# A change to a kernel

A Trainium2 kernel in raw Bass. Each change is traced through the code before it is run; then its result is given, and at the end why.

## The inputs

The reference program's inputs, by name, type and shape:

~~~text
x: float32 [6250, 128]
src: int32 [200000]
dst: int32 [200000]
edge_attr_64: float32 [200000, 64]
edge_type_8: int32 [200000]
edge_weight: float32 [200000]
L0_gnn_W: float32 [128, 128]
L0_gnn_b: float32 [128]
L1_gnn_node_proj_w: float32 [128, 128]
L1_gnn_node_proj_b: float32 [128]
L1_gnn_edge_W: float32 [2, 8, 128, 128]
L1_gnn_edge_b: float32 [2, 8, 128]
L1_gnn_gru_wih: float32 [2, 384, 128]
L1_gnn_gru_whh: float32 [2, 384, 128]
L1_gnn_gru_bih: float32 [2, 384]
L1_gnn_gru_bhh: float32 [2, 384]
L1_gnn_out_w: float32 [128, 128]
L1_gnn_out_b: float32 [128]
L2_gnn_W: float32 [8, 128, 16]
L2_gnn_a: float32 [8, 32, 1]
L2_gnn_ln_gamma: float32 [128]
L2_gnn_ln_beta: float32 [128]
L3_gnn_global_state: float32 [64]
L3_gnn_Wm1: float32 [128, 256]
L3_gnn_bm1: float32 [128]
L3_gnn_Wm2: float32 [128, 128]
L3_gnn_bm2: float32 [128]
L3_gnn_Wu1: float32 [128, 320]
L3_gnn_bu1: float32 [128]
L3_gnn_Wu2: float32 [128, 128]
L3_gnn_bu2: float32 [128]
L3_gnn_ln_g: float32 [128]
L3_gnn_ln_b: float32 [128]
~~~

## The kernel

This version passes the check below. Parts that the changes do not touch are left out, as marked.

~~~python
from contextlib import ExitStack
import concourse.bass as bass
from concourse import mybir
F32 = mybir.dt.float32
BF16 = mybir.dt.bfloat16
I32 = mybir.dt.int32
U8 = mybir.dt.uint8
U32 = mybir.dt.uint32
ALU = mybir.AluOpType
ACT = mybir.ActivationFunctionType
AX = mybir.AxisListType.X
ds = bass.ds
P = 128
D = 128
N = 6250
E = 200000
NT = -(-N // P)
NPAD = NT * P
NLAST = N - (NT - 1) * P
TC = 7
NCH = NT // TC
CW = TC * P
GC = 14
GE = GC * P
NG = -(-E // GE)
SL = 4
FS = 2
# ... lines 28 to 33 left out
KCAP = -(-(NG * NT) // P) * P
KT = KCAP // P
# ... lines 36 to 42 left out
NTP = NT + 1
# ... lines 44 to 49 stand in the diff
QP = -(-NT // 4)
QC = NP * QP
TU = [3, 3, 3, 4]
CAP = 32
OVK = 3
# ... lines 55 to 60 stand in the diff
NW = 39
NCOL = 50
class Chain:
    def __init__(self, eng, sem, per_turn=0, turn=0):
        self.eng, self.sem, self.n, self.base = eng, sem, 0, turn * per_turn
    def step(self, ins):
        ins.then_inc(self.sem, 1)
        self.n += 1
        self.eng.wait_ge(self.sem, self.base + self.n)
def passed(eng, tick):
    eng.sem_inc(tick, 1)
def over(ap, n):
    return ap.unsqueeze(2).to_broadcast([ap.shape[0], ap.shape[1], n])
def rows(ap, n):
    return ap.unsqueeze(1).to_broadcast([ap.shape[0], n, ap.shape[1]])
def build(nc, x, xT, src, dst, edge_type, edge_weight, edge_attr, wpack, mats, rowpack, colpack, out):
    V = nc.vector
    def dram(name, shape, dt=F32):
        return nc.dram_tensor(name, shape, dt, kind="Internal").ap()
    items_d = dram("items_d", [KCAP + P, 4], I32)
    src_d = dram("src_d", [P, NG * GC], I32)
# ... lines 82 to 86 left out
    slott_d = dram("slott_d", [NT, QC, P], BF16)
    att_d = dram("att_d", [NPAD, 2 * H])
# ... lines 89 to 94 stand in the diff
    rec_d = dram("rec_d", [P, 2, NTP * NT], BF16)
    slot_d = dram("slot_d", [NTP, 2, NT, P], BF16)
    exb_d = dram("exb_d", [NTP, P, NT * H])
    exf_d = [dram(f"exf_d{a}", [KCAP, P, GC * H // 2]) for a in range(2)]
    def sb(ctx, name, shape, dt=F32):
        return ctx.enter_context(nc.sbuf_tensor(name, shape, dt))
    def ps(ctx, name, shape):
        return ctx.enter_context(nc.psum_tensor(name, shape, F32))
    in_stage = []
    def sems(prefix, names):
        made = [nc.alloc_semaphore(name=f"{prefix}_{n}") for n in names.split()]
        in_stage.extend(made)
        return made
# ... lines 108 to 111 left out
    with ExitStack() as whole:
        tick = whole.enter_context(nc.semaphore("tick"))
        X = sb(whole, "X", [P, NPAD])
        HB = sb(whole, "HB", [P, NPAD])
        acc = sb(whole, "acc", [P, ACCW])
        dstI = sb(whole, "dstI", [P, NG * GC], I32)
        iota_row = sb(whole, "iota_row", [P, P])
        iota_col = sb(whole, "iota_col", [P, 1])
# ... lines 120 to 133 left out
        turns_to = sb(whole, "turns_to", [1, 2 * (NCH + 1)], I32)
        turns_o = sb(whole, "turns_o", [1, NCH + 1], I32)
        turns_t = sb(whole, "turns_t", [1, NCH + 1], I32)
# ... lines 137 to 144 left out
        S = sb(whole, "S", [P, NT, 2 * H])
# ... lines 146 to 153 left out
        wt_early = sb(early, "wt_early", [P, W_HEADS * P])
        KEY0 = sb(early, "KEY0", [P, NG * GC])
# ... lines 156 to 158 left out
        first = parts.enter_context(ExitStack())
        wgt = sb(first, "wgt", [P, NG * GC])
        def W(i, n=1):
            return wt_early[:, i * P:(i + n) * P] if i < W_HEADS else wt_late[:, (i - W_HEADS) * P:(i - W_HEADS + n) * P]
        with ExitStack() as ctx:
# ... lines 164 to 169 left out
            cols = sb(ctx, "cols", [P, NCOL])
# ... lines 171 to 174 left out
            with nc.Block() as block:
                @block.sync
                def _(sp):
# ... lines 178 to 183 left out
                    sp.dma_start(cols[:], colpack).then_inc(small_in, 16)
                    sp.dma_start(wall[:], mats[:, D:2 * D]).then_inc(small_in, 16)
# ... lines 186 to 192 stand in the diff
                    sp.dma_start(wgt_d, wgt[:]).then_inc(stored, 16)
# ... lines 194 to 198 left out
                def _(pool):
# ... lines 200 to 210 left out
                    own.step(nc.gpsimd.tensor_tensor(out=wr3, in0=wr3, in1=FLD[:, :, 3, :], op=ALU.subtract))
# ... lines 212 to 218 stand in the diff
                    pe.matmul(sps[:, 256:384], vecs[0:ED, 0, :], W(W_U1G)[0:ED, :], start=True, stop=True)
                    pe.matmul(sps[:, 384:512], vecs[:, 1, :], W(W_U1A), start=True, stop=True).then_inc(mini, 1)
# ... lines 221 to 443 left out
        with ExitStack() as ctx:
# ... lines 445 to 468 left out
            OHd = sb(ctx, "prep_OHd", [P, 2, GC, P], BF16)
            iob = sb(ctx, "prep_iob", [P, P], BF16)
# ... lines 471 to 477 stand in the diff
# ... lines 478 to 482 left out
            item_ready = sems("prep", " ".join(f"item_ready{s}" for s in range(SL)))
            zeroed, posted, hotd, hot_key, scaled, wdone, prefix_ready, prefix_free, hot_rank, place_ready, place_free = sems(
                "prep", "zeroed posted hotd hot_key scaled wdone prefix_ready prefix_free hot_rank place_ready place_free")
            product, done, chain, final, turned, dsq, rooted, tidy, scaled_rows, filled, copied, cleared, over_ready = sems(
# ... lines 487 to 506 stand in the diff
                    for q0, q1 in zip(cut, cut[1:]):
                        sp.wait_ge(copied, q1)
                        t0, t1 = q0 * TQ, q1 * TQ
                        if q1 == NTQ:
                            sp.wait_ge(cleared, 1)
# ... lines 512 to 518 stand in the diff
                    pool.wait_ge(zeroed, 1)
                    n = pool.value_load(turns_to[0:1, NCH:NCH + 1], min_val=1, max_val=KCAP // SL)
                    with pool.Fori(0, n) as i:
                        for s in range(SL):
# ... lines 523 to 542 left out
# ... lines 543 to 552 stand in the diff
# ... lines 553 to 556 left out
                            for c in range(GC):
# ... lines 558 to 564 stand in the diff
                        act.copy(TB[:, t0:t1].rearrange("j i f r -> j (i f r)"),
# ... lines 566 to 571 left out
                def _(dve):
# ... lines 573 to 581 left out
                    own.step(V.tensor_tensor(out=lower[:], in0=over(iota_row[:, 0:GC], GC), in1=rows(iota_row[:, 0:GC], GC),
# ... lines 583 to 588 stand in the diff
# ... lines 589 to 598 left out
                    def key_hot(k, s, own):
# ... lines 600 to 608 left out
                        V.tensor_tensor(out=halves(OJ[:, par]), in0=pairs(key2[:], BK), in1=same_rows(iob[:, 0:BK], BK),
                                        op=ALU.is_equal).then_inc(hot_key, 1)
                        own.step(V.tensor_tensor(out=twin[:], in0=over(key2[:, :, 0], GC), in1=rows(key2[:, :, 0], GC),
# ... lines 612 to 617 stand in the diff
                        return (dve.value_load(itm[0:1, s, 2:3], min_val=0, max_val=NG - 1),
# ... lines 619 to 704 left out
# ... lines 705 to 710 stand in the diff
# ... lines 711 to 730 left out
                def _(pe):
# ... lines 732 to 756 left out
                    def degrees(k, s):
                        par = s % 2
                        pe.wait_ge(hotd, k + 3)
                        pe.wait_ge(done, k + 3)
# ... lines 761 to 766 stand in the diff
# ... lines 767 to 771 left out
                    n = pe.value_load(turns_to[0:1, NCH:NCH + 1], min_val=1, max_val=KCAP // SL)
# ... lines 773 to 783 stand in the diff
# ... lines 784 to 796 left out
        with ExitStack() as ctx:
# ... lines 798 to 825 left out
            PS = ps(ctx, "ty_PS", [P, 8, 512])
# ... lines 827 to 833 left out
            with nc.Block() as block:
# ... lines 835 to 847 stand in the diff
                              allow_small_or_imprecise_dtypes=True).then_inc(iotas, 1)
# ... lines 849 to 1013 left out
        def turns_between(eng, ends, c, body, free):
            with eng.If(ends[c] < ends[c + 1]):
                with eng.Fori(ends[c], ends[c + 1]) as i:
# ... lines 1017 to 1024 stand in the diff
                G = sb(ctx, f"{name}_G", [P, sl, GC, D])
# ... lines 1026 to 1031 left out
                PS = ps(ctx, f"{name}_PS", [P, 8, 512])
# ... lines 1033 to 1041 left out
                gathered = [sems(name, " ".join(f"gathered{s}_{h}" for h in range(len(steps)))) for s in range(sl)]
# ... lines 1043 to 1049 stand in the diff
                    typ = sb(ctx, f"{name}_typ", [P, NG * GC], I32)
# ... lines 1051 to 1055 left out
                    wgt = sb(ctx, f"{name}_wgt", [P, NG * GC])
# ... lines 1057 to 1063 stand in the diff
                    attr_in = sems(name, " ".join(f"attr_in{s}" for s in range(sl)))
                    ep_ready, summed = sems(name, "ep_ready summed")
                run = stage(ctx, name, PS, buf, st, acc_ready, done)
                with nc.Block() as block:
                    @block.sync
                    def _(sp):
# ... lines 1070 to 1076 stand in the diff
                        if typed is not None:
# ... lines 1078 to 1140 left out
                    @block.vector
# ... lines 1142 to 1148 stand in the diff
                        dve.wait_ge(idx_in, 16)
                        dve.wait_ge(nxt_in, 16)
                        for s in range(sl):
                            pick(s)
# ... lines 1153 to 1163 stand in the diff
                            g = [None] * sl
# ... lines 1165 to 1234 left out
                    def _(pe):
# ... lines 1236 to 1289 left out
                        else:
                            with pe.Fori(0, NCH) as c:
                                turns(pe, to, c, items)
                                pe.wait_ge(acc_ready, c + 1)
# ... lines 1294 to 1300 stand in the diff
                if gcn:
# ... lines 1302 to 1313 stand in the diff
                U = len(HU)
# ... lines 1315 to 1317 left out
                ex_in = sems(name, "ex_in0 ex_in1")
# ... lines 1319 to 1324 stand in the diff
                        if gcn:
                            for c in range(NCH):
# ... lines 1327 to 1332 stand in the diff
                                sp.wait_ge(scaled, c + 1)
                                sp.dma_start(heads_d[c * CW:(c + 1) * CW].rearrange("(t p) f -> p t f", p=P),
                                             tiles3(HB[:, c * CW:(c + 1) * CW])).then_inc(stored, 16)
                        def load(n, ip):
# ... lines 1337 to 1343 stand in the diff
# ... lines 1344 to 1352 left out
                        load(NT // 2, 0)
# ... lines 1354 to 1360 stand in the diff
                            sp.wait_ge(back, 16)
# ... lines 1362 to 1367 stand in the diff
                    @block.vector
                    def _(dve):
# ... lines 1370 to 1372 left out
# ... lines 1373 to 1379 stand in the diff
# ... lines 1380 to 1399 left out
                        def target_hot(n, v):
# ... lines 1401 to 1403 left out
                            V.tensor_tensor(out=hd[:, par, 0:nb], in0=over(recd[:, ds(n * (2 * NT) + (ip * NT + at), nb)], P),
                                            in1=rows(iota1[:], nb), op=ALU.is_equal).then_inc(hotD, 1)
# ... lines 1406 to 1416 stand in the diff
# ... lines 1417 to 1440 left out
                    def _(act):
                        act.sem_inc(taken, 1)
                        for a in range(3):
                            for c in range(NCH):
# ... lines 1445 to 1456 stand in the diff
# ... lines 1457 to 1466 left out
# ... lines 1467 to 1478 stand in the diff
# ... lines 1479 to 1488 left out
        def typed_pass(name, l):
            with ExitStack() as ctx:
# ... lines 1491 to 1500 left out
                Gov = sb(ctx, f"{name}_Gov", [P, D])
# ... lines 1502 to 1507 stand in the diff
                recv_in, iotas, setup, part, rest, hotT, hotD, got, evA, evD, added, paired, taken_a, formed, taken, ov_in, ov_hot = sems(
# ... lines 1509 to 1517 left out
                with nc.Block() as block:
                    @block.sync
                    def _(sp):
# ... lines 1521 to 1524 left out
                        def load(i, h):
# ... lines 1526 to 1539 stand in the diff
                                  allow_small_or_imprecise_dtypes=True).then_inc(iotas, 1)
                        for i in range(NT):
                            pool.wait_ge(paired, i * NP + 1)
# ... lines 1543 to 1549 stand in the diff
# ... lines 1550 to 1586 left out
                        def take(i, v):
                            n, par = TU[v % len(TU)], v % 2
                            w = 512 if n > 3 else 3 * P
                            dve.wait_ge(got, i * U + v + 3)
                            dve.wait_ge(added, i * U + v + 1)
                            V.tensor_copy(Gb[:, par, 2, 0:w], GP[:, 3 * par + 2, 0:w]).then_inc(evD, 1)
# ... lines 1593 to 1619 left out
                        def take(i, v):
                            n, par = TU[v % len(TU)], v % 2
                            w = 512 if n > 3 else 3 * P
                            act.wait_ge(got, i * U + v + 3)
                            act.wait_ge(added, i * U + v + 1)
                            act.copy(Gb[:, par, 0:2, 0:w], GP[:, 3 * par:3 * par + 2, 0:w]).then_inc(evA, 1)
# ... lines 1626 to 1714 left out
            def load(self, sp):
                pass
            def sync(self, sp):
                pass
        def banks(PS, b, n=CW):
            return PS[:, b:b + 2].rearrange("p a n -> p (a n)")[:, 0:n]
        HW_ = CW // 2
        def row_writer(ctx, name, l, PS, node_tile, bank=0):
# ... lines 1723 to 1749 left out
                def sync(self, sp):
                    for s in range(2):
                        sp.wait_ge(stored[s], (NCH * per[s] + 1) * 16)
            return RowWriter()
        def gcn_end(ctx, name, PS, buf, st, acc_ready, done):
            st_, r, sq, xT = buf
            ap_, tp, hp = banks(PS, 0), banks(PS, 2), PS[:, 2:4, 0:HW_]
            staged, turned, nchain, var_ready, rooted, normed, xturned, xcopied, hprod, hready = sems(
# ... lines 1758 to 1765 stand in the diff
                        sp.dma_start(X[:, at], x[:, at]).then_inc(x_in[c], 16)
# ... lines 1767 to 1894 left out
        def ggnn_end(ctx, name, PS, buf, st, acc_ready, done):
            r, sq, xT, hs = buf
            op_, tp, xp, sp_ = banks(PS, 0), banks(PS, 2), banks(PS, 4), PS[:, 6, 0:TC * 2 * H]
# ... lines 1898 to 1904 stand in the diff
# ... lines 1905 to 1915 left out
                def vector(self, dve, c):
                    gru.vector(dve, c)
                    STEPS = 4 + NORM_STEPS
# ... lines 1919 to 1924 stand in the diff
                    dve.sem_inc(normed, 1)
# ... lines 1926 to 2009 left out
                def sync(self, sp):
                    for c in range(NCH):
                        sp.wait_ge(kept, c + 1)
                        sp.dma_start(msg_d[c * CW:(c + 1) * CW].rearrange("(t p) f -> p t f", p=P),
                                     tiles3(HB[:, c * CW:(c + 1) * CW])).then_inc(stored, 16)
                    sp.wait_ge(stored, 16 * NCH)
# ... lines 2016 to 2062 left out
                def sync(self, sp):
                    for c in range(NCH):
                        sp.wait_ge(done, c + 1)
                        full = min((c + 1) * CW, NPAD - P)
                        sp.dma_start(out[c * CW:full].rearrange("(t p) f -> p t f", p=P),
                                     tiles3(X[:, c * CW:full])).then_inc(stored, 16)
                    sp.dma_start(out[NPAD - P:N], X[0:NLAST, NPAD - P:]).then_inc(stored, 16)
                    sp.wait_ge(stored, 16 * (NCH + 1))
# ... lines 2071 to 2073 left out
        for l, stage in enumerate((ggnn_next, ggnn_end)):
# ... lines 2075 to 2078 left out
        recD = sb(gat, "recD", [P, NTP * NT], BF16)
# ... lines 2080 to 2183 left out
                        def load(n, ip):
                            sp.wait_ge(hotT, n * W2 + (ip + 1) * U)
                            sp.dma_start(rowsb[:, ip].rearrange("p f n -> p (f n)"),
                                         slot_d[ds(n * 2 + ip, 1)].rearrange("i f j r -> i (f j r)").to_broadcast([P, 2 * NB])
                                         ).then_inc(rows_in[ip], 16)
# ... lines 2189 to 2584 left out
# ... lines 2585 to 2592 stand in the diff
# ... lines 2593 to 2602 left out
    attr = np.zeros((NG * GE, ED), f32)
# ... lines 2604 to 2660 left out
~~~

## The check

Each version is built for the chip and then run in the instruction-level simulator with its race detector on. The run must end, and the outputs must be finite and agree with the reference within bounds. A version can fail by a data race, a semaphore race, a deadlock, NaN or inf, wrong values, a read of memory that it has not written, or a refusal by the build. The simulator fills memory that was never written with NaN and refuses most reads of bytes that still belong to an earlier tile. The race detector takes semaphore waits and drains, with what follows from them, as order. Queue order serves between TensorE's matmuls and transposes, except in the row-tile case below; on another engine it does not order a compute instruction's write after an earlier compute instruction's read, whatever the distance. It also counts as data races, when nothing orders them, two engines on one PSUM bank and 32-partition quadrant, reads included; two matmuls from different row tiles of one tiling mode into one bank and quadrant; and two Pool instructions in which different Q7 cores both read or both write the same 16 partitions, the cores being counted from each operand's start partition. A wait on an engine's compute instruction covers its earlier compute instructions. Most reads of SBUF or PSUM bytes last written under another tensor's name are refused, padding included.

## Change 1, to the kernel above

~~~diff
--- before.py
+++ after.py
@@ -44,6 +44,8 @@
 NB = NT * P
 BK = 2 * NT
 MISS = 100000.0
+NSLOT = NT * NT * P
+ETC = NG * GC // (2 * NT)
 AU = [17, 16, 16]
 HU = [12, 12, 12, 13]
 NP = T_PAIRS = 4
@@ -55,6 +57,7 @@
 TB_I = 7
 TBC = TB_I * NT
 assert sum(TU) == QP and NT == 7 * TB_I
+assert NG * GC == 2 * NT * ETC
 assert NT == NCH * TC and NG <= P and GC % 2 == 0
 W_PROJ, W_EDGE, W_IH, W_HH, W_OUT, W_HEADS, W_M1X, W_M1E, W_M1G, W_U1X, W_U1A, W_U1G, W_U2 = (
     0, 1, 17, 23, 29, 30, 31, 32, 34, 35, 36, 37, 38)
@@ -89,6 +92,11 @@
     sj_d = dram("sj_d", [ACCW, 6 * H], BF16)
     heads_d = dram("heads_d", [NPAD, D])
     msg_d = dram("msg_d", [NPAD, D])
+    x1_d = dram("x1_d", [P, NPAD])
+    si_d = dram("si_d", [P, NG * GC], I32)
+    et_d = dram("et_d", [P, NG * GC, D])
+    es_d = dram("es_d", [NSLOT + NG * GE, D])
+    es_tiles = es_d[0:NSLOT].rearrange("(i r j) f -> i r (j f)", r=P, j=NT)
     dst2_d = dram("dst2_d", [NG, GE], I32)
     dst2p_d = dram("dst2p_d", [P, NG * GC], I32)
     wgt_d = dram("wgt_d", [P, NG * GC])
@@ -186,7 +194,6 @@
                     sp.dma_start(bias[:, 0:10, :].rearrange("p a n -> p (a n)"), rowpack.to_broadcast([P, 10 * D])).then_inc(small_in, 16)
                     sp.dma_start(wm2[:], mats[:, 2 * D:3 * D]).then_inc(w_in, 16)
                     sp.dma_start(wt_late[:], wpack[:, W_HEADS * P:NW * P]).then_inc(w_in, 16)
-                    sp.dma_start(wt_early[:], wpack[:, 0:W_HEADS * P]).then_inc(w_in, 16)
                     sp.wait_ge(src_in, 16)
                     sp.dma_start(src_d, srcI[:]).then_inc(stored, 16)
                     sp.wait_ge(wgt_in, 16)
@@ -212,7 +219,7 @@
                     own.step(nc.gpsimd.tensor_copy(FLD[:, :, 4, :], wr3))
                 @block.tensor
                 def _(pe):
-                    pe.wait_ge(w_in, 16 * 3)
+                    pe.wait_ge(w_in, 16 * 2)
                     pe.wait_ge(made, 2)
                     pe.matmul(sps[:, 0:16], W(W_HEADS), cols[:, 32:32 + 2 * H], start=True, stop=True)
                     pe.matmul(sps[:, 128:256], vecs[0:ED, 0, :], W(W_M1G)[0:ED, :], start=True, stop=True)
@@ -471,7 +478,14 @@
             flag = sb(ctx, "prep_flag", [1, 1])
             tmore = sb(ctx, "prep_tmore", [1, NCH + 1])
             zero = sb(ctx, "prep_zero", [P, P], BF16)
+            attrs = wt_early[:, 0:2 * GC // 2 * P].rearrange("p (b q n) -> p b q n", b=2, n=P)
+            terms = wt_early[:, 2 * GC // 2 * P:][:, 0:GC * D]
+            spare_rows = wt_early[:, 0:NG * GC]
+            SIF = OHr[:].rearrange("p a c n -> p (a c n)").bitcast(F32)[:, 0:NG * GC]
+            SI = OHd[:].rearrange("p a c n -> p (a c n)").bitcast(I32)[:, 0:NG * GC]
+            ET_STEPS = [(0, 2), (2, 4), (4, 6), (6, GC // 2)]
             PS = ps(ctx, "prep_PS", [P, 8, 512])
+            tbank = [PS[:, 2, :], PS[:, 7, :]]
             prefix, total = PS[:, 0, 0:BK], PS[:, 1, 0:BK]
             tps = PS[:, 2, 0:NT * 4].rearrange("p (t w) -> p t w", w=4)
             over_all = PS[0:1, 7, 0:1]
@@ -487,20 +501,50 @@
                 "prep", "product done chain final turned dsq rooted tidy scaled_rows filled copied cleared over_ready")
             totalled, slots_out, begun, taken = sems("prep", "totalled slots_out begun taken")
             fields_blank, ends_out, cleaned = sems("prep", "fields_blank ends_out cleaned")
-            KEY_STEPS, RANK_STEPS, ADD_STEPS = 5, 8, 2
+            attr_in = sems("prep", "attr_in0 attr_in1")
+            terms_out = sems("prep", "terms_out0 terms_out1")
+            term_ready, term_taken, terms_done, spares, si_ready = sems("prep", "term_ready term_taken terms_done spares si_ready")
+            KEY_STEPS, RANK_STEPS, ADD_STEPS = 6, 8, 2
             STEPS = KEY_STEPS + RANK_STEPS + ADD_STEPS
             with nc.Block() as block:
                 @block.sync
                 def _(sp):
                     n = sp.value_load(turns_to[0:1, NCH:NCH + 1], min_val=1, max_val=KCAP // SL)
                     sp.wait_ge(zeroed, 1)
-                    with sp.Fori(0, n) as i:
+                    def group(s):
+                        passed(sp, tick)
+                        return sp.value_load(itm[0:1, s % SL, 2:3], min_val=0, max_val=NG - 1)
+                    def store_terms(k, s, h):
+                        cols = (GC - 6) if h == 0 else 6
+                        sp.wait_ge(term_taken, k * 4 + 2 * h + 12)
+                        sp.wait_ge(terms_out[h], k * 16 + 48)
+                        sp.dma_start(et_d[:, ds(group(s) * GC + h * (GC - 6), cols), :].rearrange("p c f -> p (c f)"),
+                                     terms[:, h * (GC - 6) * D:(h * (GC - 6) + cols) * D]).then_inc(terms_out[h], 16)
+                    def turn(i, begun):
                         for s in range(SL):
-                            sp.wait_ge(done, i * SL + s + 1)
-                            sp.dma_start(itm[:, s, :], items_d[ds(i * SL + s, 1), :].to_broadcast([P, 4])
+                            k = i * SL + s
+                            sp.wait_ge(done, k + 1)
+                            sp.dma_start(itm[:, s, :], items_d[ds(k, 1), :].to_broadcast([P, 4])
                                          ).then_inc(item_ready[s], 16)
+                            if begun or s >= 2:
+                                store_terms(k - 2, s - 2, 1)
+                            sp.wait_ge(item_ready[s], i * 16 + 16)
+                            sp.dma_start(attrs[:, s % 2].rearrange("p q n -> p (q n)"),
+                                         edge_attr[ds(group(s), 1)].rearrange("a p n -> (a p) n")).then_inc(attr_in[s % 2], 16)
+                            if begun or s >= 1:
+                                store_terms(k - 1, s - 1, 0)
+                    turn(0, False)
+                    with sp.Fori(1, n) as i:
+                        turn(i, True)
+                    store_terms(n * SL - 2, SL - 2, 1)
+                    store_terms(n * SL - 1, SL - 1, 0)
+                    store_terms(n * SL - 1, SL - 1, 1)
+                    for h in range(2):
+                        sp.wait_ge(terms_out[h], n * (16 * SL) + 48)
                     sp.wait_ge(final, 1)
                     sp.dma_start(tf_d, RECS[:, 0:2, :]).then_inc(ends_out, 16)
+                    sp.wait_ge(si_ready, 1)
+                    sp.dma_start(si_d, SI).then_inc(slots_out, 16)
                     sp.wait_ge(cleaned, 1)
                     sp.dma_start(rec_d, RECS[:, 0:2, :]).then_inc(slots_out, 16)
                     cut = [0, 5, 10, NTQ]
@@ -512,7 +556,7 @@
                             t1 = NTP
                         for f in range(2):
                             sp.dma_start(slot_d[t0:t1, f].rearrange("i j r -> j i r"), TB[:, t0:t1, f, :]).then_inc(slots_out, 16)
-                    sp.wait_ge(slots_out, 7 * 16)
+                    sp.wait_ge(slots_out, 8 * 16)
                 @block.gpsimd
                 def _(pool):
                     nc.gpsimd.memset(OJF[:], 0.0).then_inc(fields_blank, 1)
@@ -543,10 +587,19 @@
                             nc.gpsimd.tensor_copy(wm[:, par, 0:3], fg[:, 2:5, :]).then_inc(posted, 1)
                             pool.wait_ge(posted, k + 1)
                             passed(pool, tick)
+                    pool.wait_ge(terms_done, 1)
+                    pool.iota(spare_rows, [[P, NG * GC]], base=NSLOT, channel_multiplier=1,
+                              allow_small_or_imprecise_dtypes=True).then_inc(spares, 1)
                 @block.scalar
                 def _(act):
                     act.wait_ge(zeroed, 1)
                     act.wait_ge(fields_blank, 1)
+                    def take_terms(k, h):
+                        act.wait_ge(terms_out[h], k * 16 + 48)
+                        for st in (2 * h, 2 * h + 1):
+                            a, b = ET_STEPS[st]
+                            act.wait_ge(term_ready, k * 4 + st + 1)
+                            act.copy(terms[:, a * 2 * D:b * 2 * D], tbank[st % 2][:, 0:(b - a) * 2 * D]).then_inc(term_taken, 1)
                     n = act.value_load(turns_to[0:1, NCH:NCH + 1], min_val=1, max_val=KCAP // SL)
                     with act.Fori(0, n) as i:
                         for s in range(SL):
@@ -558,7 +611,13 @@
                                 for f in range(2):
                                     ins = act.activation(OJF[:, par, c, f, :], OJ[:, par, c, :], ACT.Copy,
                                                          scale=fld[:, par, f, c:c + 1])
+                                if c == 4:
+                                    take_terms(k, 0)
                             ins.then_inc(scaled, 1)
+                            take_terms(k, 1)
+                    act.wait_ge(term_taken, n * (4 * SL) + 10)
+                    passed(act, tick)
+                    act.sem_inc(terms_done, 1)
                     for q in range(NTQ):
                         t0, t1 = q * TQ, min((q + 1) * TQ, NT)
                         act.wait_ge(filled, q + 1)
@@ -583,6 +642,9 @@
                                              op=ALU.is_gt))
                     own.step(V.memset(zero[:], 0.0))
                     dve.sem_inc(zeroed, 1)
+                    dve.sem_inc(term_taken, 10)
+                    for h in range(2):
+                        dve.sem_inc(terms_out[h], 48)
                     dve.sem_inc(done, 2)
                     dve.sem_inc(hot_key, 2)
                     dve.sem_inc(scaled, 2)
@@ -612,6 +674,8 @@
                                                  op=ALU.is_equal))
                         own.step(V.tensor_tensor(out=twin[:], in0=twin[:], in1=lower[:], op=ALU.mult))
                         own.step(V.tensor_reduce(within[:, par], twin[:], AX, ALU.add))
+                        own.step(V.scalar_tensor_tensor(out=within[:, par], in0=win[:], scalar=0.0, in1=within[:, par],
+                                                        op0=ALU.is_equal, op1=ALU.mult))
                         assert own.n - n0 == KEY_STEPS
                     def places(s):
                         passed(dve, tick)
@@ -705,6 +769,14 @@
                     own.step(V.tensor_reduce(nsum[:], RK[:], AX, ALU.max))
                     own.step(V.tensor_scalar(nsum[:], nsum[:], float(P), None, ALU.is_ge))
                     dve.sem_inc(over_ready, 1)
+                    own.step(V.tensor_single_scalar(SI, dstI[:], 7, op=ALU.arith_shift_right))
+                    own.step(V.scalar_tensor_tensor(out=SIF, in0=SI, scalar=float(P - 1), in1=RK[:], op0=ALU.mult, op1=ALU.add))
+                    own.step(V.scalar_tensor_tensor(out=SIF, in0=SIF, scalar=float(NT), in1=KEY0[:], op0=ALU.mult, op1=ALU.add))
+                    own.step(V.tensor_scalar(SI, RK[:], float(P), 1e7, ALU.is_ge, ALU.mult))
+                    own.step(V.tensor_tensor(out=SIF, in0=SIF, in1=SI, op=ALU.max))
+                    dve.wait_ge(spares, 1)
+                    own.step(V.tensor_tensor(out=SI, in0=SIF, in1=spare_rows, op=ALU.min))
+                    dve.sem_inc(si_ready, 1)
                     dve.wait_ge(rooted, 1)
                     own.step(V.scalar_tensor_tensor(out=dinv[:], in0=deg[:, 0, :], scalar=0.0, in1=dinv[:],
                                                     op0=ALU.is_gt, op1=ALU.mult))
@@ -761,6 +833,17 @@
                         for c in range(GC):
                             mm = pe.matmul(dps[par], wm[:, par, :, c], OHd[:, par, c, :], start=c == 0, stop=c == GC - 1)
                         mm.then_inc(product, 1)
+                    def edge_terms(i, s, h):
+                        k = i * SL + s
+                        if h == 0:
+                            pe.wait_ge(attr_in[s % 2], i * (16 * SL // 2) + s // 2 * 16 + 16)
+                        for st in (2 * h, 2 * h + 1):
+                            pe.wait_ge(term_taken, k * 4 + st + 9)
+                            a, b = ET_STEPS[st]
+                            for q in range(a, b):
+                                mm = pe.matmul(tbank[st % 2][:, (q - a) * 2 * D:(q - a + 1) * 2 * D], attrs[:, s % 2, q, :],
+                                               W(W_M1E, 2), start=True, stop=True)
+                            mm.then_inc(term_ready, 1)
                     pe.wait_ge(zeroed, 1)
                     pe.wait_ge(fields_blank, 1)
                     pe.matmul(prefix, zero[:], zero[:, 0:BK], start=True, stop=True)
@@ -773,11 +856,14 @@
                     with pe.Fori(0, n) as i:
                         for s in range(SL):
                             k = i * SL + s
+                            edge_terms(i, s, 0)
                             ranks(i, s)
                             place(k - 1, (s - 1) % SL)
+                            edge_terms(i, s, 1)
                             degrees(k, s)
                     place(n * SL - 1, SL - 1)
                     pe.wait_ge(final, 1)
+                    pe.wait_ge(terms_done, 1)
                     for t in range(NT):
                         mm = pe.transpose(tps[:, t, :], acc[0:4, t * P:(t + 1) * P], ident[0:4, 0:4])
                     mm.then_inc(turned, 1)
@@ -835,13 +921,14 @@
                 @block.sync
                 def _(sp):
                     sp.dma_start(TF[:], tf_d).then_inc(tf_in, 16)
+                    sp.dma_start(wt_early[:], wpack[:, 0:W_HEADS * P]).then_inc(rows_out, 16)
                     sp.wait_ge(taken, NT // TB_I)
                     sp.dma_start(recv_d, recV[:].rearrange("p i a q -> p (i a q)")).then_inc(rows_out, 16)
                     for k in range(7):
                         sp.wait_ge(copied, min(2 * k + 2, -(-NT // HALF)))
                         i0, i1 = 2 * k * HALF, min((2 * k + 2) * HALF, NT)
                         sp.dma_start(slott_d[i0:i1].rearrange("i q r -> q i r"), TB[:, i0:i1, :]).then_inc(rows_out, 16)
-                    sp.wait_ge(rows_out, 8 * 16)
+                    sp.wait_ge(rows_out, 9 * 16)
                 @block.gpsimd
                 def _(pool):
                     pool.iota(cj, [[0, TB_I], [1, NT]], base=0, channel_multiplier=0,
@@ -1017,8 +1104,8 @@
                     free()
                     body(i)
         AHEAD = 3
-        def aggregate(name, table, index, stage, rest=None, attr=False, sl=SL, typed=None):
-            to = turns_t if typed is not None else turns_o if rest else turns_to[:, (sl // SL - 1) * (NCH + 1):(sl // SL) * (NCH + 1)]
+        def aggregate(name, table, index, stage, rest=None, attr=False, sl=SL, typed=None, over_only=False):
+            to = turns_t if typed is not None else turns_o if rest or over_only else turns_to[:, (sl // SL - 1) * (NCH + 1):(sl // SL) * (NCH + 1)]
             weighted, factored = rest == "weights", rest == "factors"
             with ExitStack() as ctx:
                 ctx.callback(end_stage)
@@ -1043,7 +1130,7 @@
                 items_in = sems(name, "items_in0 items_in1")
                 idx_in, nxt_in, picked, added, product, oh_ready, chain, rows_ready, acc_ready, done = sems(
                     name, "idx_in nxt_in picked added product oh_ready chain rows_ready acc_ready done")
-                if rest or typed is not None:
+                if rest or over_only or typed is not None:
                     dst2 = sb(ctx, f"{name}_dst2", [P, NG * GC], I32)
                     dsts_in, = sems(name, "dsts_in")
                 if typed is not None:
@@ -1057,7 +1144,7 @@
                 if factored:
                     exs = sb(ctx, f"{name}_exs", [P, sl, GC * H])
                     ex_in = sems(name, " ".join(f"ex_in{s}" for s in range(sl)))
-                dst_of = dst2 if rest or typed is not None else dstI
+                dst_of = dst2 if rest or over_only or typed is not None else dstI
                 if attr:
                     at_ = sb(ctx, f"{name}_at", [P, sl, GC // 2, P])
                     ep = PS[:, 0:4].rearrange("p b (h n) -> p (b h) n", h=2)[:, 0:GC // 2]
@@ -1070,7 +1157,7 @@
                         first_items = items_d[0:sl, :].rearrange("k f -> (k f)").unsqueeze(0)
                         sp.dma_start(nxt[:].rearrange("a k f -> a (k f)"), first_items).then_inc(nxt_in, 16)
                         sp.dma_start(idx[:], index).then_inc(idx_in, 16)
-                        if rest:
+                        if rest or over_only:
                             sp.dma_start(dst2[:], dst2p_d).then_inc(dsts_in, 16)
                         if weighted:
                             sp.dma_start(wgt[:], wgt_d).then_inc(dsts_in, 16)
@@ -1142,7 +1229,7 @@
                     def _(dve):
                         dve.sem_inc(added, sl)
                         V.tensor_copy(count, iota_row[:].rearrange("p (a n) -> p a n", a=2)).then_inc(chain, 1)
-                        first = 1 if rest else 2
+                        first = 1 if rest or over_only else 2
                         def pick(s):
                             g_ = dve.value_load(nxt[0:1, s, 2:3], min_val=0, max_val=NG - 1)
                             V.tensor_copy(rid[:, s], idx[:, ds(g_ * GC, GC)]).then_inc(picked, 1)
@@ -1153,11 +1240,11 @@
                         if typed is not None:
                             V.scalar_tensor_tensor(out=dst2[:], in0=none_over[:, 0:1].to_broadcast([P, NG * GC]), scalar=float(FAR),
                                                    in1=dstI[:], op0=ALU.mult, op1=ALU.add).then_inc(chain, 1)
-                        elif not rest:
+                        elif not rest and not over_only:
                             V.memset(acc[:], 0.0).then_inc(chain, 1)
                         dve.wait_ge(chain, first)
                         def items(i):
-                            if rest or typed is not None:
+                            if rest or over_only or typed is not None:
                                 dve.wait_ge(dsts_in, 32 if weighted else 16)
                             own = Chain(dve, chain)
                             own.base = i * sl + first
@@ -1294,7 +1381,7 @@
                                 run.tensor(pe, c)
                                 pe.wait_ge(done, c + 1)
         def block_pass(name, recd=None):
-            gcn = name == "gcn"
+            gcn, edge_own = name == "gcn", name == "mpnn"
             with ExitStack() as ctx:
                 ctx.callback(end_stage)
                 H3 = sb(ctx, f"{name}_H3", [P, 3, NB], BF16)
@@ -1302,12 +1389,18 @@
                     recw = sb(ctx, f"{name}_recw", [P, NTP * NT])
                     rowsb = HB[:].bitcast(BF16).rearrange("p (a n) -> p a n", a=2)
                     recd = RECS[:, 1, :]
+                    blank = sb(ctx, f"{name}_blank", [P, NB // 8])
+                elif edge_own:
+                    rowsb = HB[:].bitcast(BF16).rearrange("p (a n) -> p a n", a=2)
                 else:
                     rowsb = sb(ctx, f"{name}_rows", [P, 2, NB], BF16)
                     exr = sb(ctx, f"{name}_exr", [P, 2, NT, H])
                 hsT = sb(ctx, f"{name}_hsT", [P, 2, HU[-1], P], BF16)
                 hd = sb(ctx, f"{name}_hd", [P, 2, HU[-1], P])
-                msg = sb(ctx, f"{name}_msg", [P, 2, HU[-1], P])
+                if edge_own:
+                    et = sb(ctx, f"{name}_et", [P, len(HU), HU[-1], P])
+                else:
+                    msg = sb(ctx, f"{name}_msg", [P, 2, HU[-1], P])
                 GP = ps(ctx, f"{name}_GP", [P, 8, 512])
                 gp = [GP[:, 3 * b:3 * b + 3].rearrange("p a n -> p (a n)").rearrange("p (b n) -> p b n", n=P) for b in range(2)]
                 accp, odd = GP[:, 6, 0:P], GP[:, 7, 0:P]
@@ -1319,6 +1412,8 @@
                 chain, scaled, stored, part, rest, hotT, hotD, got, weighed, added, taken, back = sems(
                     name, "chain scaled stored part rest hotT hotD got weighed added taken back")
                 listed, weights = sems(name, "listed weights")
+                et_in = sems(name, " ".join(f"et_in{u}" for u in range(U)))
+                relued, blanked, cleared = sems(name, "relued blanked cleared")
                 with nc.Block() as block:
                     @block.sync
                     def _(sp):
@@ -1327,6 +1422,8 @@
                                 sp.dma_start(gcn_d[c * CW:(c + 1) * CW].rearrange("(t p) f -> p t f", p=P),
                                              tiles3(HB[:, c * CW:(c + 1) * CW])).then_inc(stored, 16)
                             sp.wait_ge(stored, NCH * 16)
+                            sp.wait_ge(rest, NCH)
+                        elif edge_own:
                             sp.wait_ge(rest, NCH)
                         else:
                             for c in range(NCH):
@@ -1337,7 +1434,14 @@
                             sp.wait_ge(hotT, n * W2 + (ip + 1) * U)
                             sp.dma_start(rowsb[:, ip], slot_d[ds(n * 2 + ip, 1), 0].rearrange("i j r -> i (j r)").to_broadcast([P, NB])
                                          ).then_inc(rows_in[ip], 16)
-                            if not gcn:
+                            if edge_own:
+                                for u in range(U):
+                                    if not (isinstance(n, int) and n == 0 and ip == 0):
+                                        sp.wait_ge(added, n * W2 + ip * U + u - 1)
+                                    sp.dma_start(et[:, u, 0:HU[u]].rearrange("p b f -> p (b f)"),
+                                                 es_tiles[ds(n * 2 + ip, 1), :, first_of[u] * D:(first_of[u] + HU[u]) * D]
+                                                 .rearrange("i r n -> (i r) n")).then_inc(et_in[u], 16)
+                            elif not gcn:
                                 sp.wait_ge(weighed, n * W2 + (ip + 1) * U)
                                 sp.dma_start(exr[:, ip].rearrange("p b h -> p (b h)"), exb_d[ds(n * 2 + ip, 1)].rearrange("i p f -> (i p) f")
                                              ).then_inc(ex_in[ip], 16)
@@ -1354,7 +1458,10 @@
                         if gcn:
                             sp.wait_ge(listed, 32)
                         for ip in range(2):
-                            sp.wait_ge((rows_in if gcn else ex_in)[ip], 16 * (NT // 2 + 1 - ip))
+                            sp.wait_ge((rows_in if gcn or edge_own else ex_in)[ip], 16 * (NT // 2 + 1 - ip))
+                        if edge_own:
+                            for u in range(U):
+                                sp.wait_ge(et_in[u], 16 * NT)
                         if gcn:
                             sp.wait_ge(hotT, NT * U + W2)
                             sp.dma_start(tiles3(HB[:]), gcn_d.rearrange("(t p) f -> p t f", p=P)).then_inc(back, 16)
@@ -1362,6 +1469,7 @@
                     @block.gpsimd
                     def _(pool):
                         if gcn:
+                            nc.gpsimd.memset(blank[:], 0.0).then_inc(blanked, 1)
                             nc.gpsimd.tensor_tensor(out=recw[:], in0=RECS[:, 2, :], in1=RECS[:, 3, :], op=ALU.add).then_inc(weights, 1)
                             pool.wait_ge(weights, 1)
                             nc.gpsimd.tensor_tensor(out=recw[:], in0=recw[:], in1=RECS[:, 4, :], op=ALU.add).then_inc(weights, 1)
@@ -1373,7 +1481,7 @@
                         dve.sem_inc(added, 2)
                         own = Chain(dve, chain)
                         own.step(V.memset(acc[:, NPAD:], 0.0))
-                        if not gcn:
+                        if not gcn and not edge_own:
                             own.step(V.tensor_scalar(den[:], den[:], 1e-30, None, ALU.max))
                             own.step(V.reciprocal(den[:], den[:]))
                             denf = den[:].rearrange("p t h -> p (t h)")
@@ -1406,11 +1514,18 @@
                         def weigh(n, v):
                             ip, u, par = v // U, v % U, v % 2
                             at, nb = first_of[u], HU[u]
-                            if u == 0 and not gcn:
+                            if u == 0 and not gcn and not edge_own:
                                 dve.wait_ge(ex_in[ip], n * 16 + 16)
                             dve.wait_ge(got, n * W2 + v + 3)
-                            dve.wait_ge(added, n * W2 + v + 1)
-                            if gcn:
+                            if edge_own:
+                                dve.wait_ge(et_in[u], n * 32 + ip * 16 + 16)
+                            else:
+                                dve.wait_ge(added, n * W2 + v + 1)
+                            if edge_own:
+                                if nb > 12:
+                                    V.tensor_tensor(out=et[:, u, 12], in0=et[:, u, 12], in1=odd, op=ALU.add)
+                                V.tensor_tensor(out=et[:, u, 0:12], in0=et[:, u, 0:12], in1=gp[par], op=ALU.add).then_inc(weighed, 1)
+                            elif gcn:
                                 if nb > 12:
                                     V.tensor_scalar(msg[:, par, 12], odd, recw[:, ds(n * (2 * NT) + (ip * NT + at + 12), 1)], None, ALU.mult)
                                 V.tensor_tensor(out=msg[:, par, 0:12], in0=gp[par],
@@ -1445,12 +1560,34 @@
                                 at = slice(c * CW, (c + 1) * CW)
                                 if a:
                                     act.wait_ge(rest, (a - 1) * NCH + c + 1)
-                                elif not gcn:
+                                elif not gcn and not edge_own:
                                     act.wait_ge(scaled, c + 1)
                                 act.copy(H3[:, a, at], (acc if a else HB)[:, at]).then_inc(part, 1)
-                        with act.Fori(0, NT) as i:
+                        def take(i):
                             act.wait_ge(added, i * U + U + 2)
                             act.copy(acc[:, ds(i * P, P)], accp).then_inc(taken, 1)
+                        def relu(i, u):
+                            act.wait_ge(weighed, i * U + u + W2 + 1)
+                            act.activation(et[:, u, 0:HU[u]], et[:, u, 0:HU[u]], ACT.Relu).then_inc(relued, 1)
+                        if edge_own:
+                            for u in range(U):
+                                relu(0, u)
+                            with act.Fori(1, NT) as i:
+                                relu(i, 0)
+                                take(i - 1)
+                                for u in range(1, U):
+                                    relu(i, u)
+                            take(NT - 1)
+                        else:
+                            if gcn:
+                                act.wait_ge(blanked, 1)
+                            with act.Fori(0, NT) as i:
+                                if gcn:
+                                    act.dma_start(es_tiles[ds(i, 1)].rearrange("i r (m n) -> (i r) m n", m=8),
+                                                  rows(blank[:], 8)).then_inc(cleared, 16)
+                                take(i)
+                            if gcn:
+                                act.wait_ge(cleared, 16 * NT)
                     @block.tensor
                     def _(pe):
                         pe.wait_ge(part, 3 * NCH)
@@ -1467,12 +1604,15 @@
                         def adds(n, v):
                             ip, u, par = v // U, v % U, v % 2
                             pe.wait_ge(hotD, n * W2 + v + 1)
-                            pe.wait_ge(weighed, n * W2 + v + W2 + 1)
+                            if edge_own:
+                                pe.wait_ge(relued, n * W2 + v + 1)
+                            else:
+                                pe.wait_ge(weighed, n * W2 + v + W2 + 1)
                             if u == 0:
                                 pe.wait_ge(taken, n * 2 + ip + 1)
                             for b in range(HU[u]):
                                 j = first_of[u] + b
-                                mm = pe.matmul(accp, msg[:, par, b, :], hd[:, par, b, :], start=j == 0, stop=j == NT - 1)
+                                mm = pe.matmul(accp, et[:, u, b, :] if edge_own else msg[:, par, b, :], hd[:, par, b, :], start=j == 0, stop=j == NT - 1)
                             mm.then_inc(added, 1)
                         def body(n, begun, units=W2):
                             for v in range(units):
@@ -1502,6 +1642,11 @@
                 OHov = sb(ctx, f"{name}_OHov", [P, T * P])
                 iota_t = sb(ctx, f"{name}_iota_t", [P, T * P])
                 iota2b = sb(ctx, f"{name}_iota2b", [P, 2 * P], BF16)
+                ET = X[:, 0:2 * ETC * D].rearrange("p (b c f) -> p b c f", b=2, f=D)
+                SI = X[:, 2 * ETC * D:2 * ETC * D + NG * GC].bitcast(U32)
+                et_in = sems(name, "et_in0 et_in1")
+                scattered = sems(name, "scattered0 scattered1")
+                si_in, = sems(name, "si_in")
                 GP = ps(ctx, f"{name}_GP", [P, 8, 512])
                 h_in = sems(name, " ".join(f"h_in{c}" for c in range(NCH)))
                 rows_in = sems(name, "rows_in0 rows_in1")
@@ -1526,14 +1671,30 @@
                             sp.wait_ge(hotT, i * U + (h + 1) * (U // 2))
                             sp.dma_start(rowsb[:, h], slott_d[ds(i, 1), h * (QC // 2):(h + 1) * (QC // 2)].rearrange("i q r -> i (q r)")
                                          .to_broadcast([P, QC // 2 * P])).then_inc(rows_in[h], 16)
+                        def load_terms(i, b, before):
+                            if not isinstance(i, int) or i >= 2:
+                                sp.wait_ge(scattered[b], before * (16 * ETC))
+                            sp.dma_start(ET[:, b].rearrange("p c f -> p (c f)"),
+                                         et_d[:, ds((i + l * NT) * ETC, ETC), :].rearrange("p c f -> p (c f)")).then_inc(et_in[b], 16)
                         sp.wait_ge(setup, 3)
                         for h in range(2):
                             load(0, h)
-                        with sp.Fori(1, NT) as i:
-                            for h in range(2):
-                                load(i, h)
+                        sp.dma_start(SI.bitcast(I32), si_d).then_inc(si_in, 16)
+                        for i in range(2):
+                            load_terms(i, i, 0)
+                        def two_tiles(m, last):
+                            for b in range(2):
+                                for h in range(2):
+                                    load(m * 2 + (b + 1), h)
+                                if not last or b == 0:
+                                    load_terms(m * 2 + (b + 2), b, m + 1)
+                        with sp.Fori(0, NT // 2 - 1) as m:
+                            two_tiles(m, False)
+                        two_tiles(NT // 2 - 1, True)
                         for h in range(2):
                             sp.wait_ge(rows_in[h], 16 * NT)
+                        for b in range(2):
+                            sp.wait_ge(et_in[b], 16 * (NT // 2 + 1 - b))
                     @block.gpsimd
                     def _(pool):
                         pool.iota(iota_t[:], [[1, T * P]], base=1, channel_multiplier=0,
@@ -1543,7 +1704,17 @@
                             pool.indirect_dma_start(
                                 Gov[:], None, h_d[l], bass.IndirectOffsetOnAxis(ap=ov_src[:, i:i + 1].bitcast(U32), axis=0)
                             ).then_inc(ov_in, 16)
+                            if i == 0:
+                                pool.wait_ge(si_in, 16)
+                            pool.wait_ge(et_in[i % 2], i // 2 * 16 + 16)
+                            for c in range(ETC):
+                                at = (l * NT + i) * ETC + c
+                                pool.indirect_dma_start(
+                                    es_d, bass.IndirectOffsetOnAxis(ap=SI[:, at:at + 1], axis=0), ET[:, i % 2, c, :], None
+                                ).then_inc(scattered[i % 2], 16)
                         pool.wait_ge(ov_in, 16 * NT)
+                        for b in range(2):
+                            pool.wait_ge(scattered[b], 16 * ETC * (NT // 2 + 1 - b))
                     @block.vector
                     def _(dve):
                         dve.sem_inc(hotT, U)
@@ -1758,8 +1929,15 @@
                 name, "staged turned nchain var_ready rooted normed xturned xcopied hprod hready")
             table = row_writer(ctx, name, 0, PS, lambda m, t: HB[:, m * CW + t * P:m * CW + (t + 1) * P], bank=4)
             x_in = sems(name, " ".join(f"x_in{c}" for c in range(NCH)))
+            x_kept, = sems(name, "x_kept")
             class GcnEnd(Stage):
-                before, sync = table.before, table.sync
+                before = table.before
+                def sync(self, sp):
+                    for c in range(NCH):
+                        sp.wait_ge(normed, c + 1)
+                        sp.dma_start(x1_d[:, c * CW:(c + 1) * CW], X[:, c * CW:(c + 1) * CW]).then_inc(x_kept, 16)
+                    sp.wait_ge(x_kept, 16 * NCH)
+                    table.sync(sp)
                 def load(self, sp):
                     for c in range(NCH):
                         at = slice(c * CW, (c + 1) * CW)
@@ -1898,7 +2076,10 @@
             gru = gru_parts(name, 1, PS, buf)
             oprod, nchain, var_ready, rooted, normed, xturned, xcopied, heads = sems(
                 name, "oprod nchain var_ready rooted normed xturned xcopied heads")
+            x_back, = sems(name, "x_back")
             class GgnnEnd(Stage):
+                def load(self, sp):
+                    sp.dma_start(X[:], x1_d).then_inc(x_back, 16)
                 def scalar(self, act, c):
                     gru.scalar(act, c)
                     root(act, st, var_ready, rooted, c, 1, 0)
@@ -1919,6 +2100,7 @@
                     own = Chain(dve, nchain, STEPS, c)
                     at, r3 = ds(c * CW, CW), tiles3(r)
                     dve.wait_ge(oprod, c + 1)
+                    dve.wait_ge(x_back, 16)
                     own.step(V.tensor_tensor(out=r, in0=X[:, at], in1=op_, op=ALU.add))
                     own.step(V.tensor_tensor(out=r3, in0=r3, in1=rows(bias[:, B_OUT, :], TC), op=ALU.add))
                     own.step(norm(dve, own, r, st, var_ready, rooted, c, 1, 0, r))
@@ -2585,8 +2767,9 @@
         look.close()
         block_pass("heads", recd=recD[:])
         aggregate("gat_edges", heads_d, src_d, gat_end, rest="factors", sl=FS)
+        block_pass("mpnn", recd=recD[:])
         gat.close()
-        aggregate("mpnn_edges", msg_d, src_d, mpnn_end, attr=True, sl=SL)
+        aggregate("mpnn_edges", msg_d, src_d, mpnn_end, attr=True, sl=FS, over_only=True)
 _INS = ['x', 'xT', 'src', 'dst', 'edge_type', 'edge_weight', 'edge_attr', 'wpack', 'mats', 'rowpack', 'colpack']
 def by_partition(np, a, fill):
     full = np.full(NG * GE, fill, dtype=a.dtype)
~~~

### Trace

1. Hunks in order.
 - Constants NSLOT = 307328 and ETC = 16. DRAM x1_d, si_d, et_d, es_d and the view es_tiles.
 - Block one: the wt_early load leaves; PE's w_in wait drops from 48 to 32.
 - Prep: attrs, terms and spare_rows alias wt_early; SIF and SI alias OHr and OHd; tbank is PSUM banks 2 and 7. New semaphores attr_in, terms_out, term_ready, term_taken, terms_done, spares, si_ready. KEY_STEPS becomes 6, slots_out 128.
 - ty block: wt_early loaded there, rows_out 144.
 - aggregate: over_only.
 - block_pass: an "mpnn" form with et, relued, et_in; gcn gains blank, which zeroes es_tiles.
 - typed_pass: ET and SI in X, indirect scatters to es_d.
 - GcnEnd saves X to x1_d; GgnnEnd reloads it. Calls: an mpnn block, then mpnn_edges with sl=FS.

2. Removed load. Does block one's PE read wt_early? The printed operands are W(W_HEADS), W_M1G, W_U1G and W_U1A, all index 29 or more, hence wt_late. Remaining loads on w_in are wm2 and wt_late: 32. W(W_M1E, 2) in prep is index 32, also wt_late, already loaded. Closed.

3. Aliases. wt_early has 29*128 = 3712 columns; `2 * GC // 2 * P` is 1792, so attrs is 0..1792 and terms 1792..3584. spare_rows (1568) overlays attrs only. The first write of attrs is the sp DMA, before PE reads it on attr_in. terms is written by ACT before the store reads it. OHr's shape is left out; OHd gives 2*14*128 bf16 = 1792 words, enough for 1568.

4. term_taken by hand. DVE gives 10. Step number m = 4k+st waits for m+9. m=0: 9, m=1: 10, m=2: 11, which is the take of step 0 from the same bank (bank 2). ACT's first take needs term_ready, which needs PE past the 10, so the initial increment is ordered before ACT's. Store h=0 of k=0 waits 12 (steps 0 and 1 taken), h=1 waits 14. The end wait is 16n+10, every take. PE writes one of the banks 2 and 7 while ACT reads the other, so no collision. Matmuls of 256 columns fit two to a 512 bank; start=True clears bits only and nothing accumulates, as the Trainium skill states for PSUM.

5. terms_out: DVE gives 48. ACT for item k waits 48+16k, the store of item k-1 landed; the store waits the same. Item 0: 48; item 1: 64; end 64n+48 after 4n stores. One DMA per semaphore is in flight, so the skill's warning about two DMAs sharing a semaphore does not bite. Column ranges 0..1024 and 1024..1792 match ET_STEPS.

6. attrs reuse: in turn k the attr DMA follows store_terms(k-2, ., 1), whose term_taken wait shows PE finished all four steps of k-2. attr_in[s%2] gets two loads a turn; the wait 32i + 16*(s//2) + 16 gives 16, 16, 32, 32. Could sp's value_load of itm race with the later itm rewrite? Slot k-2 is read in turn k and rewritten in turn k+2; between them, turn k+1 waits for the completion of that store, issued after the load. Closed.

7. Is there a cycle? ACT take(k,1) needs store(k-1,1), in sp turn k+1, which waits done k+2. PE's degrees(k) already waits `done, k + 3`, so done does not wait for PE's next turn. PE edge_terms(k+1,0) needs take(k,1) and attr(k+1), both following that store. sp turn k+1 issues its item before any store wait. ACT take(k,0) needs edge_terms(k,0), which follows degrees(k-1), independent of ACT's item k. No cycle in the printed lines.

8. Prep tail. tps shares bank 2; PE waits terms_done first. The iota waits terms_done, hence after PE's attrs reads. SI is written before `spares`; PE's last OHd reads must then be over, and DVE's waits up to the RK reduction are left out. Slot value: (127i + r)*49 + KEY0; with KEY0 = 49i + j this is 6272i + 49r + j, which es_tiles expects. Spare rows end at 307328+127+128*1567 = 508031, the last row of es_d, and are exact in fp32. Padding's dst value is left out. slots_out: si_d, rec_d and six slot stores make 8. rows_out: 1+1+7 = 9.

9. Clearing es_d: 6272 per partition as 8 x 784; blank is 784 wide, and act waits blanked. The loop writes 49 tiles and waits 784 before the block ends; scatters come in later blocks. Spare rows are never read.

10. typed_pass. ET takes 4096 columns of X and SI 1568: 5664 of 6272. Loads: m=0 loads tiles 2 and 3 after scattered 256 each; the last, m=23, loads tile 48 after 24*256. Rows 1..48 are all loaded. et_in ends at 25 and 24 loads. Each scatter waits et_in, and SI waits si_in. Tile t's scatter needs paired 4t+1, whose rows were issued before sp's wait for it. Two scatters in flight would conflict only on equal rows; real slots are unique by tile pair and rank, overflow goes to its own spare row.

11. X contents: GcnEnd stores each chunk after normed and waits x_kept; GgnnEnd's vector waits x_back before reading X. Whether ggnn_next reads X is left out.

12. mpnn block. HB becomes rowsb after `rest, NCH`, when DVE has read every chunk (and ACT's copies precede). et[u] reload for tile t waits 4t+u-1: adds of (t-1,u) bring 2+4(t-1)+u+1, equal. weigh waits et_in 16(t+1). relu waits t*4+u+9 on weighed, matching the old bias W2. adds waits relued 4t+u+1. take(i-1) sits after relu(i,0), which needs no add of tile i-1 beyond u=2; PE's tile i u=0 waits taken i+1. No cycle.

13. Weigh loses `dve.wait_ge(added, n * W2 + v + 1)`. Did that also guard hd, which target_hot rewrites two units later? Three lines of target_hot stand unprinted before its write, so this cannot be settled from the print; et itself is guarded by step 12.

14. mpnn_edges: over_only gives no acc memset, first = 1 for the single count increment, dst2 loaded with dsts_in 16 and waited. acc holds all tiles after take(48). et (26624 B) replaces rows, exr and msg, so this block is smaller than heads; sl falls from 4 to 2.

15. No fault follows from the printed lines. The riskiest new access is the reload of et under PE's reads, closed by `sp.wait_ge(added, n * W2 + ip * U + u - 1)`; the remaining doubt lies in hd's guard and the padding rows. The forecast is a pass.

Verdict before the run: it passes the check (chance of passing: 69 in 100).

### Result

The version passed the check. It also gave the right result on a Trainium2 chip.

## Why change 1 passed

A near version failed with a data race:

~~~text
RaceCondition: Single-core race (core 0)
WRITE(es_d) without proper synchronization with prior op WRITE(es_d) that updates typed1_scattered0 to 6192, but this WRITE only waited on typed1_scattered0 >= 6144 since its last clear or decrement (7120 increments before that are not counted). Both are SDMA packets (numbered per (queue, engine) ring, over the whole run, in the order their producers registered them): prior is packet #1708 on SWDGE queue 0 (qPoolDynamic) engine 8; current is packet #1709 on SWDGE queue 0 (qPoolDynamic) engine 8: same ring (engine 8), but no packet from #1708 up to (not including) #1709 carries DMB or WB, and a [cut]
[cut]
~~~

From that version to this one (the hunks that bear on the fault; one other is left out):

~~~diff
--- before.py
+++ after.py
@@ -96,5 +96,5 @@
     si_d = dram("si_d", [P, NG * GC], I32)
     et_d = dram("et_d", [P, NG * GC, D])
-    es_d = dram("es_d", [NSLOT + P, D])
+    es_d = dram("es_d", [NSLOT + NG * GE, D])
     es_tiles = es_d[0:NSLOT].rearrange("(i r j) f -> i r (j f)", r=P, j=NT)
     dst2_d = dram("dst2_d", [NG, GE], I32)
@@ -479,7 +479,7 @@
             tmore = sb(ctx, "prep_tmore", [1, NCH + 1])
             zero = sb(ctx, "prep_zero", [P, P], BF16)
-            dump = sb(ctx, "prep_dump", [P, 1])
             attrs = wt_early[:, 0:2 * GC // 2 * P].rearrange("p (b q n) -> p b q n", b=2, n=P)
             terms = wt_early[:, 2 * GC // 2 * P:][:, 0:GC * D]
+            spare_rows = wt_early[:, 0:NG * GC]
             SIF = OHr[:].rearrange("p a c n -> p (a c n)").bitcast(F32)[:, 0:NG * GC]
             SI = OHd[:].rearrange("p a c n -> p (a c n)").bitcast(I32)[:, 0:NG * GC]
@@ -588,4 +588,7 @@
                             pool.wait_ge(posted, k + 1)
                             passed(pool, tick)
+                    pool.wait_ge(terms_done, 1)
+                    pool.iota(spare_rows, [[P, NG * GC]], base=NSLOT, channel_multiplier=1,
+                              allow_small_or_imprecise_dtypes=True).then_inc(spares, 1)
                 @block.scalar
                 def _(act):
@@ -639,5 +642,4 @@
                                              op=ALU.is_gt))
                     own.step(V.memset(zero[:], 0.0))
-                    own.step(V.tensor_scalar(dump[:], iota_col[:], float(NSLOT), None, ALU.add))
                     dve.sem_inc(zeroed, 1)
                     dve.sem_inc(term_taken, 10)
@@ -773,5 +775,6 @@
                     own.step(V.tensor_scalar(SI, RK[:], float(P), 1e7, ALU.is_ge, ALU.mult))
                     own.step(V.tensor_tensor(out=SIF, in0=SIF, in1=SI, op=ALU.max))
-                    own.step(V.tensor_scalar(SI, SIF, dump[:, 0:1], None, ALU.min))
+                    dve.wait_ge(spares, 1)
+                    own.step(V.tensor_tensor(out=SI, in0=SIF, in1=spare_rows, op=ALU.min))
                     dve.sem_inc(si_ready, 1)
                     dve.wait_ge(rooted, 1)
~~~

The easiest place to break is the set of scatters into `es_d`. In `typed_pass` Pool issues `ETC` = 16 `indirect_dma_start` calls per tile with no wait between them. The Trainium skill says two DMAs through the same engine are not ordered, so nothing but distinct rows keeps these writes apart.

Real slots lie below `NSLOT` and differ. Every edge with rank `P` or more is pushed to 1e7 and cut back by `op=ALU.min` against `spare_rows`. The iota, `[[P, NG * GC]], base=NSLOT, channel_multiplier=1`, gives partition p, column c the row `NSLOT` + p + 128c, distinct up to 307328 + 200703 = 508031, the last row of `es_d`.

In the near version `es_d` had only `NSLOT + P` rows and the cut went to `dump[:, 0:1]`, one row per partition. Two columns with an entry cut so on one partition, an edge or padding, then hit the same row. The message shows such a clash, likely of padding entries: the prior write brings `typed1_scattered0` to 6192 = 24 × 256 + 48, likely the third scatter of tile 48, while the current write was covered only to 6144, the value `load_terms` waits for before that tile. Those rows are never read through `es_tiles`; whether the clash would harm a run on a chip was not tried.

The trace in hindsight. The deciding step is 10, "overflow goes to its own spare row", with step 8's row range up to 508031; both recount correctly.

Step 2 is false in "index 29 or more, hence wt_late": `W_HEADS` is 30, so index 29 is in `wt_early`; the operands used are 30, 34, 37 and 36. Step 3 is false in "29*128 = 3712 columns": it is 30 × 128 = 3840. `attrs` and `terms` end at 3584, so both conclusions stand.

Steps 3, 7, 8, 11 and 13 lean on left-out lines. The pass settles, for this check, the doubts over `hd`, `OHr`'s size, the padding edges and `ggnn_next`'s use of `X`.

To carry over. When a change scatters rows by index through DMAs issued without waits between them, check that discarded entries also get distinct destination rows across all scatters that can be in flight, not only within one.
